# A change to a kernel

A Trainium2 kernel in raw Bass. Each change is traced through the code before it is run; then its result is given, and at the end why.

## The inputs

From the reference program:

~~~python
kernel_name = 'mk_seq_preln_d4_jaxref_r8_61da82'
~~~

The reference program's inputs, by name, type and shape:

~~~text
L0_attn_x: float32 [4, 512, 128]
L0_attn_Wq: float32 [128, 128]
L0_attn_Wk: float32 [128, 128]
L0_attn_Wv: float32 [256, 128]
L0_attn_Wg: float32 [256, 128]
L0_attn_Wgk1: float32 [32, 128]
L0_attn_Wgk2: float32 [128, 32]
L0_attn_bgk2: float32 [128]
L0_attn_Wout: float32 [128, 256]
L0_attn_rms_w: float32 [64]
L0_ffn_w_gate: float32 [16, 128]
L0_ffn_w1_e: float32 [16, 64, 128]
L0_ffn_w3_e: float32 [16, 64, 128]
L0_ffn_w2_e: float32 [16, 128, 64]
L0_ffn_w1_s: float32 [128, 128]
L0_ffn_w3_s: float32 [128, 128]
L0_ffn_w2_s: float32 [128, 128]
L1_attn_q_a: float32 [16, 128, 64]
L1_attn_q_b: float32 [16, 64, 8]
L1_attn_k_a: float32 [16, 128, 64]
L1_attn_k_b: float32 [16, 64, 8]
L1_attn_v_w: float32 [128, 128]
L1_attn_v_b: float32 [128]
L1_attn_o_w: float32 [128, 128]
L1_attn_o_b: float32 [128]
L1_ffn_up: float32 [8, 256, 128]
L1_ffn_gate: float32 [8, 256, 128]
L1_ffn_down: float32 [8, 128, 256]
L1_ffn_router: float32 [8, 128]
L1_ffn_w_up_s: float32 [256, 128]
L1_ffn_w_gate_s: float32 [256, 128]
L1_ffn_w_down_s: float32 [128, 256]
L2_attn_ln1_g: float32 [128]
L2_attn_ln1_b: float32 [128]
L2_attn_ln2_g: float32 [128]
L2_attn_ln2_b: float32 [128]
L2_attn_ca_sub_w: float32 [2, 384, 128]
L2_attn_ca_Wl_w: float32 [1, 2]
L2_attn_ca_W_w: float32 [384, 128]
L2_attn_ca_B_w: float32 [384, 128]
L2_attn_ca_sub_b: float32 [2, 384]
L2_attn_ca_Wl_b: float32 [1, 2]
L2_attn_ca_W_b: float32 [384]
L2_attn_ca_B_b: float32 [384]
L2_attn_cp_sub_w: float32 [2, 128, 128]
L2_attn_cp_Wl_w: float32 [1, 2]
L2_attn_cp_W_w: float32 [128, 128]
L2_attn_cp_B_w: float32 [128, 128]
L2_attn_cp_sub_b: float32 [2, 128]
L2_attn_cp_Wl_b: float32 [1, 2]
L2_attn_cp_W_b: float32 [128]
L2_attn_cp_B_b: float32 [128]
L2_attn_cf_sub_w: float32 [2, 512, 128]
L2_attn_cf_Wl_w: float32 [1, 2]
L2_attn_cf_W_w: float32 [512, 128]
L2_attn_cf_B_w: float32 [512, 128]
L2_attn_cf_sub_b: float32 [2, 512]
L2_attn_cf_Wl_b: float32 [1, 2]
L2_attn_cf_W_b: float32 [512]
L2_attn_cf_B_b: float32 [512]
L2_attn_cm_sub_w: float32 [2, 128, 512]
L2_attn_cm_Wl_w: float32 [1, 2]
L2_attn_cm_W_w: float32 [128, 512]
L2_attn_cm_B_w: float32 [128, 512]
L2_attn_cm_sub_b: float32 [2, 128]
L2_attn_cm_Wl_b: float32 [1, 2]
L2_attn_cm_W_b: float32 [128]
L2_attn_cm_B_b: float32 [128]
L2_ffn_w1_w: float32 [512, 128]
L2_ffn_w1_s: float32 [512]
L2_ffn_w2_w: float32 [512, 128]
L2_ffn_w2_s: float32 [512]
L2_ffn_h1_w: float32 [512, 512]
L2_ffn_h1_s: float32 [512]
L2_ffn_h2_w: float32 [512, 512]
L2_ffn_h2_s: float32 [512]
L2_ffn_w3_w: float32 [128, 512]
L2_ffn_w3_s: float32 [128]
L3_attn_Wq: float32 [1024, 128]
L3_attn_bq: float32 [1024]
L3_attn_Wk: float32 [1024, 128]
L3_attn_bk: float32 [1024]
L3_attn_Wv: float32 [1024, 128]
L3_attn_bv: float32 [1024]
L3_attn_Wo: float32 [128, 1024]
L3_attn_bo: float32 [128]
L3_ffn_wg: float32 [128, 8]
L3_ffn_w1: float32 [8, 128, 512]
L3_ffn_b1: float32 [8, 512]
L3_ffn_w2: float32 [8, 512, 128]
L3_ffn_b2: float32 [8, 128]
~~~

## The kernel

This version passes the check below. Parts that the changes do not touch are left out, as marked.

~~~python
from contextlib import ExitStack
import concourse.bass as bass
from concourse import mybir
import numpy as np
STAGES = (0, 1, 2, 3, 4, 5, 6, 7)
ALU = mybir.AluOpType
ACT = mybir.ActivationFunctionType
AX = mybir.AxisListType
F32 = mybir.dt.float32
F32R = mybir.dt.float32r
BF16 = mybir.dt.bfloat16
U32 = mybir.dt.uint32
P = 128
B, S, D = 4, 512, 128
# ... lines 15 to 36 left out
    def wait(self, n=None):
# ... lines 38 to 43 left out
class Shared:
    def __init__(self, nc, ctx, weights, extra):
        self.nc, self.weights, self.extra = nc, weights, extra
        self.x = ctx.enter_context(nc.sbuf_tensor("x_resid", [P, NT, D], F32))
# ... lines 48 to 56 left out
        if 3 in weights:
            self.fields_cleared = ctx.enter_context(nc.semaphore("fields_cleared"))
            self.sorted_put = ctx.enter_context(nc.semaphore("sorted_rows_put"))
            self.sorted_stored = ctx.enter_context(nc.semaphore("sorted_y_stored"))
# ... lines 61 to 106 left out
class LayerNorm:
# ... lines 108 to 150 left out
    def scaled(self, dve, c):
        dve.wait_ge(self.s_rstd, c + 1)
        if c >= 2 and self.keep is None:
            dve.wait_ge(self.s_T, c - 1)
        for i in range(TPC):
            t = c * TPC + i
            self.sh.nc.vector.tensor_scalar(self.xn_tile(c, i), self.src[:, t, :], self.mv[:, t, 0:1],
                                            self.rstd[:, t:t + 1], ALU.subtract, ALU.mult).then_inc(self.s_xn, 1)
# ... lines 159 to 188 left out
    def copied(self, act, c, ps=None):
        nc = self.sh.nc
        act.wait_ge(self.s_T, c + 1)
        dst, ps = self.sh.xnT[:, c * S:(c + 1) * S], self.ps[c % 2][:, :] if ps is None else ps
        if self.split and self.affine:
            nc.scalar.activation(self.hi[:, c * S:(c + 1) * S], ps, ACT.Identity, bias=self.affine[1],
                                 scale=self.affine[0]).then_inc(self.s_hi, 1)
        elif self.split:
            nc.scalar.copy(self.hi[:, c * S:(c + 1) * S], ps).then_inc(self.s_hi, 1)
        if self.affine:
            last = nc.scalar.activation(dst, ps, ACT.Identity, bias=self.affine[1], scale=self.affine[0])
        else:
            last = nc.scalar.copy(dst, ps)
        last.then_inc(self.ready, 1)
# ... lines 203 to 210 left out
    def scalar(self, act):
        for c in range(B):
            self.copied(act, c)
# ... lines 214 to 220 left out
    def scalar(self, which=None):
# ... lines 222 to 228 left out
def ranks(nc, st, rank, s, before, gt, eq, parts=(0, 1, 2)):
# ... lines 230 to 252 left out
def gated_linear_attention(sh, stage, heads=4, dk=32, dv=64, rank=32, gate_norm=32.0, rms_eps=1e-5):
# ... lines 254 to 259 left out
    with ExitStack() as ctx:
# ... lines 261 to 265 left out
        ln = LayerNorm(sh, ctx, tag, [ps_o[:, 0, :], ps_o[:, 1, :]])
# ... lines 267 to 300 left out
        s_y, s_x = sem("y_ready"), sem("x_updated")
# ... lines 302 to 336 left out
        def emptied(job):
# ... lines 338 to 344 left out
            return [({"gk": s_gk, "z": s_z, "b": s_bs, "kd": s_kd, "y": s_x}[what], c + 1 + sum(job[2:]))]
# ... lines 346 to 417 left out
        def _(pe):
# ... lines 419 to 534 left out
            def project_out(c):
# ... lines 536 to 542 left out
                last.then_inc(s_y, 1)
# ... lines 544 to 549 left out
            def project_half(k):
# ... lines 551 to 557 left out
                last.then_inc(s_y, 1)
# ... lines 559 to 591 left out
        def _(act):
# ... lines 593 to 661 left out
            def turned_o(c):
                act.wait_ge(s_ogT, c + 1)
                if c:
                    act.wait_ge(s_y, c)
                for k in range(2):
                    nc.scalar.copy(ogT[:, k, :], ps_o[:, k, :]).then_inc(s_ogTs, 1)
            def turned_half(k):
                act.wait_ge(s_ogT, B + k)
                if k == 0:
                    act.wait_ge(s_y, B - 1)
# ... lines 672 to 674 left out
            ln.copied(act, 0)
            project(0)
            ln.copied(act, 1)
# ... lines 678 to 684 left out
            ln.copied(act, 2)
            ln.copied(act, 3)
# ... lines 687 to 714 left out
        def _(dve):
# ... lines 716 to 745 left out
            def scaled(c, levels):
                q, k = qT[:, c % 2, :], kT[:, c % 2, :]
                for n in levels:
                    dve.wait_ge(s_fac, c * NF + n + 1)
                    if n == 0:
                        dve.wait_ge(s_qk, (c + 1) * 2)
                        dve.wait_ge(s_qx[c % 2], (c // 2 + 1) * heads * 16)
                        if c == 0:
                            dve.wait_ge(s_cleared, 3)
                    if c and n <= FAR:
                        dve.wait_ge(s_round, ROUNDS * (c - 1) + 2)
                    if c and n > FAR:
                        dve.wait_ge(s_round, ROUNDS * (c - 1) + 2 + n - FAR)
                    m = GLA_LEVELS[n]
                    f = blocks(fac[:, n, :], m)
                    last = nc.vector.tensor_tensor(blocks(zkq[:, n, :], m)[:, :, 0:m], f[:, :, 0:m], blocks(k, m)[:, :, 0:m],
                                                   MUL)
                    if n < FAR:
                        last = nc.vector.tensor_tensor(blocks(zkq[:, n, :], m)[:, :, m:], f[:, :, m:], blocks(q, m)[:, :, m:],
                                                       MUL)
                    else:
                        last = nc.vector.tensor_tensor(
                            zq[:, n - FAR, :, :].rearrange("p h (n u) -> p h n u", u=m),
                            f[:, :, m:].unsqueeze(1).broadcast_to([P, heads, S // (2 * m), m]),
                            qx[:, c % 2, :, :].rearrange("p h (n u) -> p h n u", u=2 * m)[:, :, :, m:], MUL)
                    last.then_inc(s_zkq, 1)
# ... lines 772 to 847 left out
            def residual(c):
                dve.wait_ge(s_y, c + 1)
                nc.vector.tensor_tensor(sh.x[:, tiles(c), :], sh.x[:, tiles(c), :],
                                        odd_bank("y", c).rearrange("p (t d) -> p t d", t=TPC), ADD).then_inc(s_x, 1)
# ... lines 852 to 869 left out
            def residual_half(k):
                dve.wait_ge(s_y, B + k)
                ts = slice((B - 1) * TPC + k * TPC // 2, (B - 1) * TPC + (k + 1) * TPC // 2)
                nc.vector.tensor_tensor(sh.x[:, ts, :], sh.x[:, ts, :],
                                        odd_bank("y", B - 1, k).rearrange("p (t d) -> p t d", t=TPC)[:, two(k), :],
                                        ADD).then_inc(s_x, 1)
            ln.stats_of(dve, 0)
            ln.scaled(dve, 0)
# ... lines 878 to 880 left out
            ln.scaled(dve, 1)
# ... lines 882 to 885 left out
            for c in range(2, B):
                ln.scaled(dve, c)
            values(0)
            near_first(0)
            scaled(0, range(2))
            gate_input(1)
            scaled(0, range(2, NL))
            scaled_all(0)
            log_decay(1)
            for c in range(B):
# ... lines 896 to 900 left out
                if c + 1 < B:
                    scaled(c + 1, range(3))
                if c + 2 < B:
                    gate_input(c + 2)
                if c + 1 < B:
                    scaled(c + 1, range(3, NL))
# ... lines 907 to 925 left out
def route_groups(nc, st, part, s, comb, before, gt, eq, small, groups=4, top_groups=2, top=4):
# ... lines 927 to 962 left out
def routed_ffn(sh, stage, n_exp, f_exp, f_shared, score_func, route, part_steps):
# ... lines 964 to 970 left out
    with ExitStack() as ctx:
# ... lines 972 to 980 left out
        ln = LayerNorm(sh, ctx, tag, [ps_comb[0], ps_yT], split=True)
# ... lines 982 to 999 left out
        before = sb("before", [P, n_exp, n_exp], BF16)
# ... lines 1001 to 1009 left out
        s_down, s_yT, s_turned, s_x = sem("down_done"), sem("yT_copied"), sem("y_turned"), sem("x_updated")
# ... lines 1011 to 1057 left out
        def _(pe):
# ... lines 1059 to 1090 left out
            def turn_parts(c):
# ... lines 1092 to 1094 left out
                if c >= 2:
                    pe.wait_ge(s_x, c - 1)
# ... lines 1097 to 1140 left out
        def _(act):
            act.wait_ge(sh.wsem[stage], 16)
            split.scalar(range(2))
            ln.copied(act, 0)
# ... lines 1145 to 1147 left out
            for later in range(1, B):
                ln.copied(act, later)
# ... lines 1150 to 1179 left out
        def _(dve):
            nc.vector.memset(parts_wide[:, :, :], 0.0).then_inc(s_zero, 1)
            def route_part(c, part):
                st = Steps(dve, s_route, c * route_steps + sum(part_steps[:part]), part_steps[part])
                if part < n_parts - 1:
                    route(nc, st, part, scores[:, tiles(c), :], comb[:, :, :], before, gt, eq, small)
                else:
                    split3(nc.vector, st, [parts[:, :, k, :] for k in range(3)], comb[:, :, :],
                           [rest[:, k, :, :] for k in range(2)])
                st.end()
            def update(c):
                dve.wait_ge(s_turned, c + 1)
                nc.vector.tensor_tensor(sh.x[:, tiles(c), :], sh.x[:, tiles(c), :],
                                        ps_route[:, :].rearrange("p (t d) -> p t d", t=TPC), ALU.add).then_inc(s_x, 1)
            ln.stats_of(dve, 0)
            ln.stats_of(dve, 1)
            ln.scaled(dve, 0)
            ln.stats_of(dve, 2)
            ln.scaled(dve, 1)
            dve.wait_ge(s_pick, 4)
            nc.vector.tensor_copy(sel[:, :, :].rearrange("p u f -> p (u f)").rearrange("p (e f) -> p e f", e=n_exp),
                                  pick[:, :].unsqueeze(2).broadcast_to([P, n_exp, f_exp])).then_inc(s_sel, 1)
            ln.low_part(dve, 0)
            ln.stats_of(dve, 3)
            dve.wait_ge(s_zero, 1)
            dve.wait_ge(s_before, 2)
            dve.wait_ge(s_scores, 1)
            for part in range(n_parts):
                route_part(0, part)
                if part < 2:
                    ln.scaled(dve, 2 + part)
            for n in range(total):
                c, u = divmod(n, units)
                dve.wait_ge(s_silu, n + 1)
                if n >= DEEP:
                    dve.wait_ge(s_lo, n - DEEP + 1)
                if u < n_shared:
                    nc.vector.tensor_tensor(hidden[:, n % DEEP, :], silu[:, n % 2, :], ps_up[n % 2][:, :],
                                            ALU.mult).then_inc(s_hidden, 1)
                else:
                    nc.vector.tensor_tensor(gated[:, n % 2, :], silu[:, n % 2, :], ps_up[n % 2][:, :],
                                            ALU.mult).then_inc(s_gated, 1)
                    dve.wait_ge(s_gated, gated_before(n) + 1)
                    nc.vector.tensor_tensor(hidden[:, n % DEEP, :], gated[:, n % 2, :], ps_comb[n % 2][:, :],
                                            ALU.mult).then_inc(s_hidden, 1)
                if c == 0 and units - B + 1 <= u:
                    ln.low_part(dve, u - units + B)
                if c + 1 < B and 1 <= u <= n_parts:
                    if n == 1:
                        dve.wait_ge(s_scores, 2)
                    dve.wait_ge(s_partsT, c + 1)
                    route_part(c + 1, u - 1)
                if u == LAG + 1 and c >= 1:
                    update(c - 1)
            update(B - 1)
def sorted_ffn(sh, stage, n_exp=8, f_exp=256, f_shared=256):
    nc, w, tag = sh.nc, sh.w(stage), f"s{stage}"
# ... lines 1237 to 1242 stand in the diff
        sem = lambda m: sh.sem(f"{tag}_{m}")
        bank = lambda m: ctx.enter_context(nc.psum_tensor(f"{tag}_ps_{m}", [P, S], F32))
        ps_t = [bank(f"turned{i}") for i in range(2)]
        ps_gu = [bank(f"gate_up{i}") for i in range(2)]
        ps_h = [bank(f"hidden{i}") for i in range(2)]
        ps_route, ps_y = bank("route"), bank("y")
        ps_out = [ps_route, ps_y]
        xn = sb("xn", [P, NT, D + 1])
        ln = LayerNorm(sh, ctx, tag, ps_t, keep=xn[:, :, 0:D])
        ones, tri = sb("ones", [P, P], BF16), sb("tri", [P, P], BF16)
        before = sb("before", [P, n_exp, n_exp])
        AT_RUN, AT_LIMIT = n_exp, 2 * n_exp
        AT_J = AT_LIMIT + n_exp * NT
        AT_ROW = AT_J + J
        AT_SPARE = AT_ROW + J
        AT_TOKEN = AT_SPARE + J
        numbers_i = sb("numbers_int", [P, AT_TOKEN + NT], mybir.dt.int32)
        numbers = sb("numbers", [P, AT_TOKEN])
        top, best = sb("top", [P, TPC]), sb("best", [P, TPC])
        val = sb("val", [P, TPC, n_exp])
        chosen = sb("chosen", [P, NT, n_exp], BF16)
        slot_of, picked = sb("slot_of", [P, TPC, n_exp]), sb("picked", [P, TPC, n_exp])
        where, idx = sb("where", [P, NT]), sb("idx", [P, NT], U32)
        filled, n_tiles = sb("filled", [P, n_exp, NT]), sb("n_tiles", [P, n_exp])
        ahead, first = sb("ahead", [P, n_exp, n_exp]), sb("first_tile", [P, n_exp])
        step = sb("row_step", [P, n_exp])
        past, moved = sb("past", [P, J, n_exp - 1]), sb("moved", [P, J, n_exp - 1])
        table, table_i = sb("table", [P, 2, J]), sb("table_int", [P, 2, J], mybir.dt.int32)
        silu_s, hid_s = sb("shared_silu", [P, n_sh, S]), sb("shared_hidden", [P, 2, n_sh, S])
        rows, rowsT = sb("rows", [P, RING, D + 1]), sb("rowsT", [P, 3, P])
        place_i = sb("place_int", [P, J], U32)
        silu_e, hid_e = sb("silu", [P, 2, f_exp]), sb("hidden", [P, 2, f_exp])
        hidT = sb("hiddenT", [P, 2, f_exp])
        y = sb("y", [P, J, D])
        back = sb("back", [P, NT, D])
        run = numbers[:, AT_RUN:AT_LIMIT]
        s_const, s_before, s_int, s_number = sem("constants_made"), sem("before_made"), sem("numbers_made"), sem("numbers_ready")
        s_route = sem("route_steps")
        s_logits, s_chosen, s_count = sem("logits_ready"), sem("choices_ready"), sem("counts_ready")
        s_idx, s_table, s_put = sem("idx_ready"), sem("table_ready"), sh.sorted_put
        s_up, s_silu, s_hid = sem("shared_gate_up_ready"), sem("shared_silu_ready"), sem("shared_hidden_ready")
        s_sdown, s_x = sem("shared_down_done"), sem("x_updated")
        s_rows = [sem(f"rows_loaded{i}") for i in range(RING)]
        s_turn, s_rowsT, s_gu = sem("rows_transposed"), sem("rowsT_ready"), sem("gate_up_ready")
        s_esilu, s_hide, s_hturn, s_hidT = sem("silu_ready"), sem("hidden_ready"), sem("hidden_transposed"), sem("hiddenT_ready")
        s_down, s_y, s_placed, s_out = sem("down_done"), sem("y_ready"), sem("places_ready"), sh.sorted_stored
        s_back = [sem(f"rows_back{c}") for c in range(B)]
        block = ctx.enter_context(nc.Block())
        def ps_logits(c):
            return ps_t[c % 2][:, 0:n_each].rearrange("p (t e) -> p t e", t=TPC)
        def ps_count(c):
            return (ps_y, ps_route)[c % 2][:, 0:n_each + n_exp]
        @block.sync
        def _(sp):
            sh.load_next(sp, stage)
            sp.wait_ge(s_table, 1)
# ... lines 1299 to 1302 left out
            for j in range(J):
# ... lines 1304 to 1307 left out
            sp.wait_ge(s_out, 16 * J)
# ... lines 1309 to 1311 left out
        @block.gpsimd
        def _(pool):
            part = lambda at, n: numbers_i[:, at:at + n]
            nc.gpsimd.iota(part(0, n_exp), pattern=[[-1, n_exp]], base=n_exp, channel_multiplier=0).then_inc(s_int, 1)
            nc.gpsimd.iota(part(AT_RUN, n_exp), pattern=[[T, n_exp]], base=0, channel_multiplier=0).then_inc(s_int, 1)
            nc.gpsimd.iota(part(AT_TOKEN, NT), pattern=[[P, NT]], base=0, channel_multiplier=1).then_inc(s_int, 1)
            ln.rstd_of(pool, 0)
            nc.gpsimd.iota(part(AT_LIMIT, n_exp * NT), pattern=[[T, n_exp], [P, NT]], base=0,
                           channel_multiplier=0).then_inc(s_int, 1)
            nc.gpsimd.iota(part(AT_J, J), pattern=[[1, J]], base=0, channel_multiplier=0).then_inc(s_int, 1)
            nc.gpsimd.iota(part(AT_ROW, J), pattern=[[P, J]], base=0, channel_multiplier=0).then_inc(s_int, 1)
            nc.gpsimd.iota(part(AT_SPARE, J), pattern=[[P, J]], base=T, channel_multiplier=1).then_inc(s_int, 1)
            nc.gpsimd.memset(ones[:, :], 1.0).then_inc(s_const, 1)
            nc.gpsimd.memset(tri[:, :], 1.0).then_inc(s_const, 1)
            ln.rstd_of(pool, 1)
            pool.wait_ge(s_const, 2)
            nc.gpsimd.affine_select(out=tri[:, :], in_=tri[:, :], compare_op=ALU.is_gt, fill=0.0, base=0,
                                    pattern=[[1, P]], channel_multiplier=-1).then_inc(s_const, 1)
            ln.rstd_of(pool, 2)
            make_before(nc, pool, before, n_exp, s_before)
            ln.rstd_of(pool, 3)
            pool.wait_ge(sh.fields_cleared, 16 * SORT_CLEARS)
            for c in range(B):
                pool.wait_ge(s_idx, c + 1)
                for t in range(c * TPC, (c + 1) * TPC):
                    nc.gpsimd.indirect_dma_start(sh.by_expert, bass.IndirectOffsetOnAxis(ap=idx[:, t:t + 1], axis=0),
                                                 xn[:, t, :], None).then_inc(s_put, 16)
            for j in range(J):
                pool.wait_ge(s_placed, j + 1)
                pool.wait_ge(s_y, j + 1)
                nc.gpsimd.indirect_dma_start(sh.by_token, bass.IndirectOffsetOnAxis(ap=place_i[:, j:j + 1], axis=0),
                                             y[:, j, :], None).then_inc(s_out, 16)
        @block.tensor
        def _(pe):
            pe.wait_ge(sh.wsem[stage], 16)
            def logits(c):
                pe.wait_ge(ln.ready, c + 1)
                for i in range(TPC):
                    at = (c * TPC + i) * P
                    last = nc.tensor.matmul(ps_logits(c)[:, i, :], sh.xnT[:, at:at + P], w["router"], start=True, stop=True)
                last.then_inc(s_logits, 1)
            def count(c):
                pe.wait_ge(s_chosen, c + 1)
                if c == 0:
                    pe.wait_ge(s_const, 3)
                if c >= 2:
                    pe.wait_ge(s_idx, c - 1)
                ps, n = ps_count(c), n_each
                flat = chosen[:, tiles(c), :].rearrange("p t e -> p (t e)")
                nc.tensor.matmul(ps[:, 0:n], tri[:, :], flat, start=True, stop=False, skip_group_check=True)
                for i in range(1, TPC):
                    nc.tensor.matmul(ps[:, i * n_exp:n], ones[:, :], flat[:, 0:n - i * n_exp], start=False,
                                     stop=(i == TPC - 1), skip_group_check=True)
                for i in range(TPC):
                    last = nc.tensor.matmul(ps[:, n:n + n_exp], ones[:, :], flat[:, i * n_exp:(i + 1) * n_exp],
                                            start=(i == 0), stop=(i == TPC - 1), skip_group_check=True)
# ... lines 1368 to 1381 stand in the diff
                                                w["down"][:, f * P:(f + 1) * P], start=(f == 0 and i == 0),
                                                stop=(f == n_sh - 1), skip_group_check=True)
                last.then_inc(s_sdown, 1)
            for c in range(2):
# ... lines 1386 to 1409 stand in the diff
                table_i[0:1, 0, :], engines=[mybir.EngineType.PE], min_val=0, max_val=(n_exp - 1) * WIDE,
                skip_runtime_bounds_check_because="each is the number of experts that lie before, times their width")
            def turn(j):
                pe.wait_ge(s_rows[j % RING], 16 * (j // RING + 1))
                pe.wait_ge(*((s_rowsT, j - 1) if j >= 2 else (s_chosen, B)))
# ... lines 1415 to 1421 stand in the diff
                pe.wait_ge(s_hide, j + 1)
                if j >= 2:
                    pe.wait_ge(s_hidT, j - 1)
                for f in range(n_f):
                    last = nc.tensor.transpose(ps_h[j % 2][:, f * P:(f + 1) * P], hid_e[:, j % 2, f * P:(f + 1) * P],
                                               sh.ident[:, :])
                last.then_inc(s_hturn, 1)
            def down(j):
                pe.wait_ge(s_hidT, j + 1)
# ... lines 1431 to 1437 stand in the diff
                                            w_f[:, bass.ds(at[j], D)], start=(f == 0), stop=(f == n_f - 1))
                last.then_inc(s_down, 1)
            turn(0)
            turn(1)
            for j in range(J + 2):
                if j < J:
                    gate_up(j)
                if j + 2 < J:
                    turn(j + 2)
                if j >= 2:
# ... lines 1448 to 1453 stand in the diff
                act.wait_ge(s_up, c * n_sh + f + 1)
                nc.scalar.activation(silu_s[:, f, :], (ps_gu, ps_h)[f][0][:, :], ACT.Silu).then_inc(s_silu, 1)
            def take_rows(j):
                act.wait_ge(s_turn, j + 1)
# ... lines 1458 to 1470 stand in the diff
            take_rows(1)
            for j in range(J + 2):
                if j < J:
                    act.wait_ge(s_gu, j + 1)
                    nc.scalar.activation(silu_e[:, j % 2, :], ps_gu[j % 2][:, 0:f_exp], ACT.Silu).then_inc(s_esilu, 1)
                if j + 2 < J:
                    take_rows(j + 2)
# ... lines 1478 to 1483 stand in the diff
            wide = lambda a: a.unsqueeze(2).broadcast_to([P, a.shape[1], n_exp])
            every = lambda a, n: a.unsqueeze(1).broadcast_to([P, n] + list(a.shape[1:]))
            desc, limit = numbers[:, 0:n_exp], numbers[:, AT_LIMIT:AT_J].rearrange("p (e t) -> p e t", e=n_exp)
            of_j, row_j, spare = numbers[:, AT_J:AT_ROW], numbers[:, AT_ROW:AT_SPARE], numbers[:, AT_SPARE:]
            def choose(c):
                dve.wait_ge(s_logits, c + 1)
                st.then(nc.vector.tensor_reduce(top[:, :], ps_logits(c), AX.X, ALU.max))
                st.then(nc.vector.tensor_tensor(val[:, :, :], ps_logits(c), wide(top[:, :]), ALU.is_equal))
                st.then(nc.vector.tensor_tensor(val[:, :, :], val[:, :, :], every(desc, TPC), ALU.mult))
                st.then(nc.vector.tensor_reduce(best[:, :], val[:, :, :], AX.X, ALU.max))
                nc.vector.tensor_tensor(chosen[:, tiles(c), :], val[:, :, :], wide(best[:, :]),
                                        ALU.is_equal).then_inc(s_chosen, 1)
            def give_slots(c):
                dve.wait_ge(s_count, c + 1)
                within = ps_count(c)[:, 0:n_each].rearrange("p (t e) -> p t e", t=TPC)
                st.then(nc.vector.tensor_tensor(slot_of[:, :, :], within, every(run, TPC), ALU.add))
                st.did(nc.vector.tensor_tensor(picked[:, :, :], slot_of[:, :, :], chosen[:, tiles(c), :], ALU.mult))
                nc.vector.tensor_tensor(run, run, ps_count(c)[:, n_each:], ALU.add).then_inc(s_number, 1)
                st.wait()
                st.then(nc.vector.tensor_reduce(where[:, tiles(c)], picked[:, :, :], AX.X, ALU.add))
                nc.vector.tensor_copy(idx[:, tiles(c)], where[:, tiles(c)]).then_inc(s_idx, 1)
                dve.wait_ge(s_number, 3 + c)
            def tables():
                st.then(nc.vector.tensor_tensor(filled[:, :, :], run.unsqueeze(2).broadcast_to([P, n_exp, NT]), limit,
                                                ALU.is_gt))
                st.then(nc.vector.tensor_reduce(n_tiles[:, :], filled[:, :, :], AX.X, ALU.add))
                dve.wait_ge(s_before, 2)
                st.then(nc.vector.tensor_tensor(ahead[:, :, :], every(n_tiles[:, :], n_exp), before[:, :, :], ALU.mult))
                st.did(nc.vector.tensor_scalar(step[:, :], n_tiles[:, :], float(-P), float(T), ALU.mult, ALU.add))
                st.then(nc.vector.tensor_reduce(first[:, :], ahead[:, :, :], AX.X, ALU.add))
                st.then(nc.vector.tensor_tensor(past[:, :, :], every(first[:, 1:], J),
                                                of_j.unsqueeze(2).broadcast_to([P, J, n_exp - 1]), ALU.is_le))
                st.did(nc.vector.tensor_tensor(moved[:, :, :], past[:, :, :], every(step[:, 0:n_exp - 1], J), ALU.mult))
                st.then(nc.vector.tensor_reduce(table[:, 0, :], past[:, :, :], AX.X, ALU.add))
                st.did(nc.vector.tensor_scalar(table[:, 0, :], table[:, 0, :], float(WIDE), None, ALU.mult))
                st.then(nc.vector.tensor_reduce(table[:, 1, :], moved[:, :, :], AX.X, ALU.add))
                st.end()
                nc.vector.tensor_tensor(table[:, 1, :], table[:, 1, :], row_j, ALU.add).then_inc(s_number, 1)
                dve.wait_ge(s_number, 3 + B)
                nc.vector.tensor_copy(table_i[:, :, :], table[:, :, :]).then_inc(s_table, 1)
            def shared_hidden(c, f):
                dve.wait_ge(s_silu, c * n_sh + f + 1)
                if c >= 2:
                    dve.wait_ge(s_sdown, c - 1)
                nc.vector.tensor_tensor(hid_s[:, c % 2, f, :], silu_s[:, f, :], (ps_gu, ps_h)[f][1][:, :],
                                        ALU.mult).then_inc(s_hid, 1)
            def add_shared(c):
                dve.wait_ge(s_sdown, c + 1)
                nc.vector.tensor_tensor(sh.x[:, tiles(c), :], sh.x[:, tiles(c), :],
                                        ps_y[:, :].rearrange("p (t d) -> p t d", t=TPC), ALU.add).then_inc(s_x, 1)
            ln.stats_of(dve, 0)
            ln.stats_of(dve, 1)
            ln.scaled(dve, 0)
            ln.stats_of(dve, 2)
            ln.scaled(dve, 1)
            ln.stats_of(dve, 3)
            dve.wait_ge(s_int, 7)
            nc.vector.tensor_copy(numbers[:, :], numbers_i[:, 0:AT_TOKEN]).then_inc(s_number, 1)
            nc.vector.tensor_copy(xn[:, :, D], numbers_i[:, AT_TOKEN:]).then_inc(s_number, 1)
            dve.wait_ge(s_number, 2)
# ... lines 1544 to 1566 stand in the diff
                    dve.wait_ge(s_rows[j % RING], 16 * (j // RING + 1))
                    nc.vector.tensor_tensor(place_i[:, j:j + 1], rows[:, j % RING, D:D + 1], spare[:, j:j + 1],
                                            ALU.min).then_inc(s_placed, 1)
                    dve.wait_ge(s_esilu, j + 1)
                    if j >= 2:
                        dve.wait_ge(s_hturn, j - 1)
                    nc.vector.tensor_tensor(hid_e[:, j % 2, :], silu_e[:, j % 2, :], ps_gu[j % 2][:, f_exp:],
                                            ALU.mult).then_inc(s_hide, 1)
                if j >= 1:
                    dve.wait_ge(s_hturn, j)
# ... lines 1577 to 1582 stand in the diff
                                        ALU.add).then_inc(s_x, 1)
def ternary_ffn(sh, stage, hid=512):
    nc, w, tag = sh.nc, sh.w(stage), f"s{stage}"
    n = hid // P
    with ExitStack() as ctx:
        sb = lambda m, shape, dt=F32: ctx.enter_context(nc.sbuf_tensor(f"{tag}_{m}", shape, dt))
        sem = lambda m: sh.sem(f"{tag}_{m}")
        bank = lambda m, shape=(P, S): ctx.enter_context(nc.psum_tensor(f"{tag}_{m}", list(shape), F32))
        ps_a = [bank(f"a{i}") for i in range(2)]
        ps_b = [bank(f"b{i}") for i in range(2)]
        ps_y = [bank(f"y{i}", (P, TPC, D)) for i in range(2)]
        ps_t = [bank(f"t{i}") for i in range(2)]
        ln = LayerNorm(sh, ctx, tag, ps_t, split=True)
        wt = [w[name].rearrange("p (k o) -> p k o", k=n) for name in ("h1", "h2")]
        split = SplitWeights(sh, ctx, tag, [w["w1"], w["w2"]] + [m[:, k, :] for m in wt for k in range(n)])
        silu = sb("silu", [P, 2, S])
        h0 = sb("h0", [P, n, S])
        h1 = sb("h1", [P, n, S])
        h2 = sb("h2", [P, n, S])
        w3s = sb("w3_scaled", [P, n, D])
        s_w3 = sem("w3_scaled_done")
        s_up, s_silu, s_h0 = sem("gate_up_ready"), sem("silu_ready"), sem("h0_ready")
        s_p1, s_h1, s_p2, s_h2 = sem("h1_summed"), sem("h1_ready"), sem("h2_summed"), sem("h2_ready")
        hi, lo = ([sb(f"h{i}_{m}", [P, n, S], F32R) for i in range(2)] for m in ("hi", "lo"))
        s_hi, s_lo = ([sem(f"h{i}_{m}_ready") for i in range(2)] for m in ("hi", "lo"))
        s_y, s_x = sem("y_summed"), sem("x_updated")
        clear = 7 in sh.weights
        if clear:
            empty = sb("empty_slots", [P, SLOTS7 // P, D + 1])
            empty_i = sb("empty_int", [P, SLOTS7 // P], mybir.dt.int32)
        s_empty = sem("empty_slots_made")
        block = ctx.enter_context(nc.Block())
        @block.sync
        def _(sp):
            sh.load_next(sp, stage)
            if clear:
                sp.wait_ge(s_empty, 3)
                sp.dma_start(sh.disp[0:SLOTS7].rearrange("(p r) d -> p r d", p=P), empty[:, :, :]).then_inc(
                    sh.slots_cleared, 16)
                sp.dma_start(sh.outs[0:2 * T].rearrange("(p r) d -> p r d", p=P), empty[:, :, 0:D]).then_inc(
                    sh.slots_cleared, 16)
                sp.wait_ge(sh.slots_cleared, 32)
        @block.gpsimd
        def _(pool):
            ln.rstd_of(pool, 0)
            split.gpsimd(pool, range(2 + n))
            for c in range(B):
                if c == 2 and clear:
                    nc.gpsimd.iota(empty_i[:, :], pattern=[[1, SLOTS7 // P]], base=T,
                                   channel_multiplier=SLOTS7 // P).then_inc(s_empty, 1)
                    nc.gpsimd.memset(empty[:, :, 0:D], 0.0).then_inc(s_empty, 1)
                    pool.wait_ge(s_empty, 2)
                    nc.gpsimd.tensor_copy(empty[:, :, D], empty_i[:, :]).then_inc(s_empty, 1)
                if c + 1 < B:
                    ln.rstd_of(pool, c + 1)
                for i, h in enumerate((h0, h1)):
                    if c == 0 and i == 1:
# ... lines 1640 to 1645 left out
        def _(pe):
            pe.sem_inc(s_p1, 1)
            pe.sem_inc(s_y, 1)
# ... lines 1649 to 1651 left out
            for c in range(B):
# ... lines 1653 to 1688 left out
                pe.wait_ge(s_x, 1 + c)
# ... lines 1690 to 1695 left out
                last.then_inc(s_y, 1)
        @block.scalar
        def _(act):
            act.wait_ge(sh.wsem[stage], 16)
            split.scalar(range(2))
            ln.copied(act, 0)
            split.scalar(range(2, 2 + n))
            for c in range(B):
# ... lines 1704 to 1707 left out
                if c + 1 < B:
                    ln.copied(act, c + 1)
                if c == 0:
                    split.scalar(range(2 + n, 2 + 2 * n))
                for s_sum, first, ps, out, scale, s_out in ((s_p1, 1, ps_a, h1, w["h1_s"], s_h1),
                                                            (s_p2, 0, ps_b, h2, w["h2_s"], s_h2)):
                    for f in range(n):
                        act.wait_ge(s_sum, first + c * n + f + 1)
                        if s_out is s_h2 and f == 0:
                            act.wait_ge(s_y, 1 + c)
# ... lines 1718 to 1720 left out
        def _(dve):
            dve.sem_inc(s_h0, 1)
            dve.sem_inc(s_x, 1)
            ln.stats_of(dve, 0)
            ln.scaled(dve, 0)
# ... lines 1726 to 1733 left out
            for c in range(B):
                for f in range(n):
# ... lines 1736 to 1743 left out
                    if f == 0 and c + 1 < B:
                        ln.scaled(dve, c + 1)
# ... lines 1746 to 1752 left out
                dve.wait_ge(s_y, 1 + c + 1)
                nc.vector.tensor_tensor(sh.x[:, tiles(c), :], sh.x[:, tiles(c), :], ps_y[0][:, :, :],
                                        ALU.add).then_inc(s_x, 1)
# ... lines 1756 to 1784 left out
def causal_plan():
    plan, total = [], B * QUADS
    for q in range(-3, total + 4):
        for name, lag, part in TEMPLATE:
# ... lines 1789 to 1793 left out
            elif name in ("v", "v_done") and g == 0 or name in ("oT", "oT_done", "y", "y_done") and g == QUADS - 1:
                plan.append((name, c))
            elif name not in ("v", "v_done", "oT", "oT_done", "y", "y_done"):
                plan.append((name, q - lag))
    return plan
def causal_attention(sh, stage, ctx, ln, probs, p1, p2, po, pm, wst, qk_bias, s_wst, wv, wo, v_bias, o_bias, scale,
# ... lines 1800 to 1825 left out
    s_oT, s_oTs, s_y, s_x = sem("o_transposed"), sem("oT_in_sbuf"), sem("y_ready"), sem("x_updated")
# ... lines 1827 to 1831 left out
    def emptied(item):
# ... lines 1833 to 1835 left out
        return {"maxT": s_sub, "v": s_v32, "oT": s_oTs, "y": s_x}[what], n + 1
# ... lines 1837 to 1842 left out
    def _(pool):
# ... lines 1844 to 1863 left out
        for q in range(B * QUADS):
            for r in range(EXPS):
# ... lines 1866 to 1869 left out
                elif r < 4:
# ... lines 1871 to 1877 left out
        if hs is not None:
            for c in range(B):
                ts = slice(c * TPC, (c + 1) * TPC)
                pool.wait_ge(s_x, c + 1)
                nc.gpsimd.tensor_tensor(sh.x[:, ts, :], sh.x[:, ts, :], hs[:, ts, :], ALU.add)
    @block.tensor
    def _(pe):
# ... lines 1885 to 1965 left out
        def project_out(item):
# ... lines 1967 to 1971 left out
            last.then_inc(s_y, 1)
        for item in plan:
            if item[0] in ("q", "k"):
                project(item)
            elif item[0] == "v":
                pe.wait_ge(s_ones, 2)
                values(item)
            elif item[0] == "max":
                scores_for_max(*item[1:])
            elif item[0] == "maxT":
                max_transposes(item)
            elif item[0] == "exp":
                scores_less_max(*item[1:])
            elif item[0] == "pv":
                pv(*item[1:])
            elif item[0] == "turn":
                turn(item[1])
            elif item[0] == "oT":
                turn_out(item)
            elif item[0] == "y":
                project_out(item)
    @block.scalar
    def _(act):
        before_scalar(act)
        act.wait_ge(s_setup, SETUP)
        for item in plan:
# ... lines 1998 to 2007 left out
            elif item[0] == "exp_done":
# ... lines 2009 to 2022 left out
            elif item[0] == "pv_done":
                act.wait_ge(s_pv, item[1] + 1)
                nc.scalar.copy(oq[:, :], po[:, :]).then_inc(s_oq, 1)
            elif item[0] == "oT_done":
# ... lines 2027 to 2029 left out
    def _(dve):
# ... lines 2031 to 2058 left out
        for item in plan:
# ... lines 2060 to 2066 left out
            elif item[0] == "v_done":
# ... lines 2068 to 2075 left out
            elif item[0] == "max":
# ... lines 2077 to 2088 left out
            elif item[0] == "less":
# ... lines 2090 to 2093 left out
            elif item[0] == "norm":
# ... lines 2095 to 2105 left out
            elif item[0] == "y_done":
                d = item[1]
                dve.wait_ge(s_y, d + 1)
                dve.wait_ge(s_bias, d + 1)
                ts = slice(d * TPC, (d + 1) * TPC)
                nc.vector.tensor_tensor(resid[:, ts, :], resid[:, ts, :],
                                        pm[:, :].rearrange("p (t d) -> p t d", t=TPC), ALU.add).then_inc(s_x, 1)
# ... lines 2113 to 2123 left out
        ln = LayerNorm(sh, ctx, tag, p1, split=True)
# ... lines 2125 to 2164 left out
def generated_attention(sh, stage):
    nc, w, tag = sh.nc, sh.w(stage), f"s{stage}"
    width = sum(n for _, n in L2_SEGMENTS)
    with ExitStack() as ctx:
# ... lines 2169 to 2178 left out
        ln = LayerNorm(sh, ctx, tag, p1, src=sh.hs, affine=(w["ln1_g"], w["ln1_b"]), split=True)
# ... lines 2180 to 2190 left out
        def params_vector(dve):
# ... lines 2192 to 2195 left out
            for c in range(2):
                ln.scaled(dve, c)
# ... lines 2198 to 2203 left out
            ln.scaled(dve, 2)
# ... lines 2205 to 2209 left out
            ln.scaled(dve, 3)
            dve.wait_ge(s_gen, 2)
        def tanh_scalar(act):
# ... lines 2213 to 2222 left out
            ln.copied(act, 0)
# ... lines 2224 to 2227 left out
            for c in range(1, B):
                ln.copied(act, c)
# ... lines 2230 to 2261 left out
def generated_mlp(sh, stage, hid=512):
# ... lines 2263 to 2265 left out
    with ExitStack() as ctx:
# ... lines 2267 to 2272 left out
        ln = LayerNorm(sh, ctx, tag, ps_t, src=sh.hs, affine=(w["ln2_g"], w["ln2_b"]))
        h = sb("h", [P, 4, S])
        s_h, s_gelu, s_y, s_x, s_bias = (sem("h_summed"), sem("h_ready"), sem("y_summed"), sem("x_updated"),
# ... lines 2276 to 2287 left out
        def _(pe):
            pe.sem_inc(s_y, 1)
            ln.turned(pe, 0)
            for c in range(B):
# ... lines 2292 to 2298 left out
                pe.wait_ge(s_x, 1 + c)
# ... lines 2300 to 2305 left out
                last.then_inc(s_y, 1)
        @block.scalar
        def _(act):
            act.sem_inc(s_gelu, 4)
            ln.copied(act, 0)
            for c in range(B):
                for f in range(n):
                    act.wait_ge(s_h, c * n + f + 1)
                    if f == 0:
                        act.wait_ge(s_y, 1 + c)
                    nc.scalar.activation(h[:, f, :], ps_h[f][:, :], ACT.Gelu_apprx_tanh,
                                         bias=gen["cf_b"][:, f:f + 1]).then_inc(s_gelu, 1)
                    if f == 1 and c + 1 < B:
                        ln.copied(act, c + 1)
        @block.vector
        def _(dve):
            dve.sem_inc(s_x, 1)
            ln.stats_of(dve, 0)
            for c in range(B):
                if c + 1 < B:
                    ln.stats_of(dve, c + 1)
                ln.scaled(dve, c)
            for c in range(B):
                dve.wait_ge(s_bias, c + 1)
                dve.wait_ge(s_y, 1 + c + 1)
                nc.vector.tensor_tensor(sh.x[:, tiles(c), :], sh.x[:, tiles(c), :], ps_y[0][:, :, :],
                                        ALU.add).then_inc(s_x, 1)
# ... lines 2333 to 2338 left out
def full_plan(pairs):
    total = B * pairs
    v_of = {2: (0, 1), 3: (2, 3), 4: (4,), 5: (5,), 6: (6,), 7: (7,)}
    plan = [("stats", 0), ("scaled", 0), ("ln", 0), ("proj", 0, 0), ("proj", 0, 1), ("max", 0, 0), ("max", 0, 1)]
    plan += [("proj", 1, 0), ("max", 0, 2), ("proj", 1, 1), ("max", 0, 3), ("v", 0, 0), ("maxT", 0), ("max", 1, 0)]
    plan += [("v", 0, 1), ("max", 1, 1)]
    for g in range(total + 1):
# ... lines 2346 to 2354 left out
        plan += [("stats", c + 1)] * (more and n == 0) + [("scaled", c + 1)] * (more and n == 1)
# ... lines 2356 to 2362 left out
def full_attention(sh, stage, heads=16, dh=64):
# ... lines 2364 to 2367 left out
    with ExitStack() as ctx:
# ... lines 2369 to 2375 left out
        ln = LayerNorm(sh, ctx, tag)
# ... lines 2377 to 2401 left out
        s_y, s_x, s_bias = sem("y_summed"), sem("x_updated"), sem("o_bias_added")
# ... lines 2403 to 2409 left out
        def emptied(item):
# ... lines 2411 to 2419 left out
            return s_x, TPC * item[1] + item[2] + 1
# ... lines 2421 to 2470 left out
        def _(pe):
# ... lines 2472 to 2481 left out
            for item in plan:
# ... lines 2483 to 2485 left out
                elif what == "proj":
# ... lines 2487 to 2494 left out
                elif what == "v":
# ... lines 2496 to 2503 left out
                elif what == "max":
# ... lines 2505 to 2516 left out
                elif what == "maxT":
# ... lines 2518 to 2522 left out
                elif what == "sc":
# ... lines 2524 to 2540 left out
                elif what == "pv":
# ... lines 2542 to 2556 left out
                elif what == "sum":
# ... lines 2558 to 2567 left out
                elif what == "out":
# ... lines 2569 to 2574 left out
                    last.then_inc(s_y, 1)
        @block.scalar
        def _(act):
# ... lines 2578 to 2581 left out
            for item in plan:
# ... lines 2583 to 2587 left out
                elif what == "proj":
# ... lines 2589 to 2593 left out
                elif what == "maxT":
# ... lines 2595 to 2602 left out
                elif what == "v":
# ... lines 2604 to 2609 left out
                elif what == "sc":
# ... lines 2611 to 2617 left out
        def _(dve):
            for item in plan:
# ... lines 2620 to 2622 left out
                elif what == "ln":
# ... lines 2624 to 2627 left out
                elif what == "scaled":
# ... lines 2629 to 2631 left out
                    ln.scaled(dve, item[1])
# ... lines 2633 to 2641 left out
                elif what == "proj":
# ... lines 2643 to 2649 left out
                elif what == "max":
# ... lines 2651 to 2657 left out
                elif what == "recip":
# ... lines 2659 to 2664 left out
                elif what == "norm":
# ... lines 2666 to 2669 left out
                    if c and n == 0:
                        dve.wait_ge(s_y, TPC * c)
                    nc.vector.tensor_tensor(oT[:, n, :], po, recip[:, :], ALU.mult).then_inc(s_norm, 1)
                elif what == "out":
                    _, c, i = item
                    t = c * TPC + i
                    dve.wait_ge(s_y, t + 1)
                    dve.wait_ge(s_bias, c + 1)
                    nc.vector.tensor_tensor(sh.x[:, t, :], sh.x[:, t, :], pj[fills[item] % 2][:, 0:D],
                                            ALU.add).then_inc(s_x, 1)
def dispatched_ffn(sh, stage, n_exp=8, hid=512, top=2):
# ... lines 2681 to 2687 left out
    with ExitStack() as ctx:
# ... lines 2689 to 2699 left out
        ln = LayerNorm(sh, ctx, tag, ps_t, keep=xn[:, :, 0:D])
# ... lines 2701 to 2709 left out
        before = sb("before", [P, n_exp, n_exp])
# ... lines 2711 to 2742 left out
        s_route, s_idx, s_second = sem("route_steps"), sem("first_idx_ready"), sem("second_idx_ready")
        s_put, s_rows, s_turn, s_rowsT = sem("rows_put"), [sem(f"rows_loaded{i}") for i in range(3)], sem("rows_transposed"), sem("rowsT_ready")
        s_up, s_hidden, s_down, s_y = sem("up_done"), sem("hidden_ready"), sem("down_done"), sem("y_ready")
        s_out, s_x = [sem(f"y_stored{i}") for i in range(2)], sem("x_steps")
# ... lines 2747 to 2770 left out
        def _(pool):
# ... lines 2772 to 2789 left out
            for c in range(B):
                pool.wait_ge(s_idx, c + 1)
# ... lines 2792 to 2796 left out
            for e in range(n_exp):
                pool.wait_ge(s_placed, e + 1)
                pool.wait_ge(s_y, e + 1)
# ... lines 2800 to 2803 left out
        def _(pe):
# ... lines 2805 to 2814 left out
            def count(c):
# ... lines 2816 to 2818 left out
                if c >= 2:
                    pe.wait_ge(s_idx, c - 1)
# ... lines 2821 to 2852 left out
            def down(e):
                pe.wait_ge(s_hidden, (e + 1) * n_up)
                if e >= 2:
                    pe.wait_ge(s_y, e - 1)
# ... lines 2857 to 2874 left out
        def _(act):
            act.wait_ge(sh.wsem[stage], 16)
            for c in range(B):
                ln.copied(act, c)
# ... lines 2879 to 2894 left out
        def _(dve):
# ... lines 2896 to 2930 left out
            def give_slots(c):
# ... lines 2932 to 2937 left out
                keep(ts, 0).then_inc(s_idx, 1)
# ... lines 2939 to 2943 left out
            ln.scaled(dve, 0)
# ... lines 2945 to 2953 left out
            ln.scaled(dve, 1)
# ... lines 2955 to 2957 left out
            for c in range(B):
# ... lines 2959 to 2961 left out
                if c + 2 < B:
                    ln.scaled(dve, c + 2)
# ... lines 2964 to 2988 left out
            for e in range(n_exp):
# ... lines 2990 to 2995 left out
                nc.vector.tensor_tensor(y[:, e % 2, :, :], ps_y[e % 2][:, :].rearrange("p (t d) -> p t d", t=n_slot),
                                        b2[:, e * D:(e + 1) * D].unsqueeze(1).broadcast_to([P, n_slot, D]),
                                        ALU.add).then_inc(s_y, 1)
            at.end()
            for n, u in enumerate(g * GROUP + i for g in groups for i in range(GROUP)):
                if u % GROUP == 0:
                    dve.wait_ge(s_back[u // GROUP], 16)
                if u >= NT:
                    dve.wait_ge(s_x, n - GROUP + 1)
                nc.vector.scalar_tensor_tensor(out=sh.x[:, u % NT, :], in0=back[:, u, :], scalar=gate[:, u:u + 1],
                                               in1=sh.x[:, u % NT, :], op0=ALU.mult, op1=ALU.add).then_inc(s_x, 1)
ROUTE_DISPATCH_STEPS = 96
def program(nc, x_in, weights, extra, out):
    with ExitStack() as ctx:
        sh = Shared(nc, ctx, weights, extra)
        sem = lambda n: ctx.enter_context(nc.semaphore(n))
        s_x, s_zero, s_id, s_half, s_out = (sem("x_loaded"), sem("ident_cleared"), sem("ident_made"),
                                            sem("mhalf_made"), sem("x_stored"))
        with nc.Block() as block:
            @block.sync
            def _(sp):
                for c in range(B):
                    sp.dma_start(sh.x[:, c * TPC:(c + 1) * TPC, :],
                                 x_in[c].rearrange("(t p) d -> p t d", p=P)).then_inc(s_x, 16)
                sh.load_weights(sp, list(weights)[0])
                sp.wait_ge(s_x, 16 * B)
# ... lines 3022 to 3143 left out
~~~

## The check

Each version is built for the chip and then run in the instruction-level simulator with its race detector on. The run must end, and the outputs must be finite and agree with the reference within bounds. A version can fail by a data race, a semaphore race, a deadlock, NaN or inf, wrong values, a read of memory that it has not written, or a refusal by the build. The simulator fills memory that was never written with NaN and refuses most reads of bytes that still belong to an earlier tile.

## Change 1, to the kernel above

~~~diff
--- before.py
+++ after.py
@@ -1237,6 +1237,7 @@
     n_f, n_sh = f_exp // P, f_shared // P
     assert n_f == 2 and n_sh == 2
     J, WIDE, RING = SORT_TILES, 3 * f_exp, 6
+    EARLY = B - 2
     n_each = n_exp * TPC
     with ExitStack() as ctx:
         sb = lambda m, shape, dt=F32: ctx.enter_context(nc.sbuf_tensor(f"{tag}_{m}", shape, dt))
@@ -1368,14 +1369,19 @@
                 last.then_inc(s_count, 1)
             def shared_up(c, f):
                 pe.wait_ge(ln.ready, c + 1)
-                if c:
+                if c == EARLY:
+                    pe.wait_ge(*((s_hide, J), (s_hidT, J))[f])
+                elif c:
                     pe.wait_ge(s_hid, (c - 1) * n_sh + f + 1)
                 for m, ps in zip(("gate", "up"), (ps_gu, ps_h)[f]):
                     last = nc.tensor.matmul(ps[:, :], w[m][:, f * P:(f + 1) * P], sh.xnT[:, cols(c)], start=True, stop=True)
                 last.then_inc(s_up, 1)
             def shared_down(c):
                 pe.wait_ge(s_hid, (c + 1) * n_sh)
-                pe.wait_ge(*((s_x, c) if c else (s_idx, B - 1)))
+                if c == EARLY:
+                    pe.wait_ge(s_y, J - 1)
+                else:
+                    pe.wait_ge(*((s_x, c) if c else (s_idx, B - 1)))
                 for i in range(TPC):
                     for f in range(n_sh):
                         last = nc.tensor.matmul(ps_y[:, i * P:(i + 1) * P], hid_s[:, c % 2, f, i * P:(i + 1) * P],
@@ -1386,24 +1392,21 @@
                 ln.turned(pe, c)
                 logits(c)
             count(0)
-            shared_up(0, 0)
             pe.wait_ge(s_chosen, 1)
             ln.turned(pe, 2)
             logits(2)
             count(1)
-            shared_up(0, 1)
             pe.wait_ge(s_chosen, 2)
             ln.turned(pe, 3)
             logits(3)
             count(2)
-            shared_up(1, 0)
+            for f in range(n_sh):
+                shared_up(0, f)
             count(3)
-            shared_down(0)
-            shared_up(1, 1)
-            shared_down(1)
-            for c in range(2, B):
-                for f in range(n_sh):
-                    shared_up(c, f)
+            for c in range(EARLY):
+                if c + 1 < EARLY:
+                    for f in range(n_sh):
+                        shared_up(c + 1, f)
                 shared_down(c)
             pe.wait_ge(s_table, 1)
             _, at = nc.values_load_multi_w_load_instructions(
@@ -1415,7 +1418,7 @@
                 nc.tensor.transpose(ps_t[j % 2][:, 0:P], rows[:, j % RING, 0:D], sh.ident[:, :]).then_inc(s_turn, 1)
             def gate_up(j):
                 pe.wait_ge(s_rowsT, j + 1)
-                pe.wait_ge(*((s_hide, j - 1) if j >= 2 else (s_hid, B * n_sh)))
+                pe.wait_ge(*((s_hide, j - 1) if j >= 2 else (s_hid, EARLY * n_sh)))
                 nc.tensor.matmul(ps_gu[j % 2][:, :], rowsT[:, j % 3, :], w["experts"][:, bass.ds(at[j], 2 * f_exp)],
                                  start=True, stop=True).then_inc(s_gu, 1)
             def turn_hidden(j):
@@ -1431,7 +1434,7 @@
                 if j >= 2:
                     pe.wait_ge(s_y, j - 1)
                 else:
-                    pe.wait_ge(*((s_idx, B), (s_x, B))[j])
+                    pe.wait_ge(*((s_idx, B), (s_x, EARLY))[j])
                 for f in range(n_f):
                     w_f = w["experts"][:, 2 * f_exp + f * P:]
                     last = nc.tensor.matmul(ps_out[j % 2][:, 0:D], hidT[:, j % 2, f * P:(f + 1) * P],
@@ -1448,6 +1451,12 @@
                     down(j - 2)
                 if 1 <= j <= J:
                     turn_hidden(j - 1)
+            for c in range(EARLY, B):
+                for f in range(n_sh):
+                    shared_up(c, f)
+                if c > EARLY:
+                    shared_down(c - 1)
+            shared_down(B - 1)
         @block.scalar
         def _(act):
             def shared_silu(c, f):
@@ -1458,13 +1467,9 @@
                 if j >= 3:
                     act.wait_ge(s_gu, j - 2)
                 nc.scalar.copy(rowsT[:, j % 3, :], ps_t[j % 2][:, 0:P]).then_inc(s_rowsT, 1)
-            ln.copied(act, 0)
-            ln.copied(act, 1)
-            shared_silu(0, 0)
-            ln.copied(act, 2)
-            shared_silu(0, 1)
-            ln.copied(act, 3)
-            for c in range(1, B):
+            for c in range(B):
+                ln.copied(act, c)
+            for c in range(EARLY):
                 for f in range(n_sh):
                     shared_silu(c, f)
             take_rows(0)
@@ -1478,6 +1483,9 @@
                 if j >= 2:
                     act.wait_ge(s_down, j - 1)
                     nc.scalar.copy(y[:, j - 2, :], ps_out[j % 2][:, 0:D]).then_inc(s_y, 1)
+            for c in range(EARLY, B):
+                for f in range(n_sh):
+                    shared_silu(c, f)
         @block.vector
         def _(dve):
             st = Steps(dve, s_route, 0, B * 7 + 10)
@@ -1544,23 +1552,20 @@
             choose(0)
             ln.scaled(dve, 2)
             give_slots(0)
+            ln.scaled(dve, 3)
             choose(1)
-            shared_hidden(0, 0)
-            ln.scaled(dve, 3)
             give_slots(1)
             choose(2)
-            shared_hidden(0, 1)
             give_slots(2)
             choose(3)
+            for f in range(n_sh):
+                shared_hidden(0, f)
             give_slots(3)
             tables()
-            for f in range(n_sh):
-                shared_hidden(1, f)
-            add_shared(0)
-            add_shared(1)
-            for c in range(2, B):
-                for f in range(n_sh):
-                    shared_hidden(c, f)
+            for c in range(EARLY):
+                if c + 1 < EARLY:
+                    for f in range(n_sh):
+                        shared_hidden(c + 1, f)
                 add_shared(c)
             for j in range(J + 1):
                 if j < J:
@@ -1577,6 +1582,12 @@
                     if j >= 3:
                         dve.wait_ge(s_down, j - 2)
                     nc.vector.tensor_copy(hidT[:, (j - 1) % 2, :], ps_h[(j - 1) % 2][:, 0:f_exp]).then_inc(s_hidT, 1)
+            for c in range(EARLY, B):
+                for f in range(n_sh):
+                    shared_hidden(c, f)
+                if c > EARLY:
+                    add_shared(c - 1)
+            add_shared(B - 1)
             for c in range(B):
                 dve.wait_ge(s_back[c], 16)
                 nc.vector.tensor_tensor(sh.x[:, tiles(c), :], sh.x[:, tiles(c), :], back[:, tiles(c), :],
~~~

### Trace

1. Hunks in order.
- `EARLY = B - 2` is added, so EARLY = 2.
- `shared_up` at c == 2 waits `s_hide`/`s_hidT` ≥ J. `shared_down` at c == 2 waits `s_y` ≥ J-1. Banks are `ps_gu`, `ps_h`, `ps_y`.
- The PE prologue is reordered. Only shared blocks 0 and 1 run before the table load.
- `gate_up` for j < 2 waits `s_hid` ≥ 4. `down(1)` waits `s_x` ≥ 2.
- After the tile loop PE gains shared blocks 2 and 3.
- ScalarE does four `copied`, then four silus early and four after its loop (`silu_s`).
- VectorE moves `scaled(3)`, `shared_hidden` and `add_shared`. Blocks 2 and 3 now sit after the tile loop and directly before the final `back` additions into `sh.x`.

2. Can the prologue deadlock? PE runs count(0), turned/logits 2, count(1), turned/logits 3, count(2), up(0,0), up(0,1), count(3). VectorE runs choose(0), scaled(2), give_slots(0), scaled(3), choose(1), give_slots(1), choose(2), give_slots(2), choose(3), shared_hidden(0,0..1), give_slots(3). give_slots(0) needs count(0), which needs `s_chosen` 1. `scaled(3)` has no `s_T` wait because `keep` is set. count(2) needs `s_chosen` 3 and `s_idx` 1, both produced without shared work. shared_hidden(0,0) needs silu(0,0), whose ScalarE predecessors are the four copies, satisfied once turned(3) has run. up(0,f) has no `s_hid` wait at c = 0. count(3) needs `s_idx` 2 and `s_chosen` 4, both issued earlier on VectorE. No cycle appears.

3. Banks in the early part. up(0,0) is the first writer of `ps_gu`, up(0,1) of `ps_h`. up(1,f) waits `s_hid` ≥ f+1, the reader of the same pair. shared_down(0) waits `s_idx` ≥ 3, so give_slots(2) has read `ps_y`; count(3) is in `ps_route`, a different bank. shared_down(1) waits `s_x` ≥ 1, which add_shared(0) gives. VectorE runs shared_hidden(1,0), (1,1), add_shared(0), add_shared(1), matching PE's up(1,*), down(0), down(1).

4. Tile loop entry. gate_up(0) and gate_up(1) wait `s_hid` ≥ 4. The increments are (0,0)=1, (0,1)=2, (1,0)=3, (1,1)=4, so both shared readers of `ps_gu` and `ps_h` are finished, and with them the readers of `silu_s`. down(0) waits `s_idx` ≥ 4, covering give_slots(3) on `ps_route`. down(1) waits `s_x` ≥ 2, covering add_shared(1) on `ps_y`. The reduced constants match the increments.

5. Loop exit, block 2. up(2,0) rewrites both `ps_gu` banks after `s_hide` ≥ J. VectorE's mult J-1 itself waited `s_esilu` ≥ J, so ScalarE's reads are covered. up(2,1) rewrites both `ps_h` banks after `s_hidT` ≥ J; `range(J + 1)` with `if j >= 1` gives exactly J copies. That closes.

6. Does `s_y` ≥ J-1 cover `ps_y` = `ps_out[1]`? J's value is in left-out lines. If J were even, tile J-1 would use `ps_y` and need `s_y` ≥ J. shared_down(2) also waits `s_hid` ≥ 6, which needs silu(2,*), issued on ScalarE behind the `y` copy of tile J-1. ScalarE is strict FIFO by the Trainium skill's PSUM page, so the last copy precedes it for either parity.

7. Block 3. up(3,f) waits `s_hid` ≥ 5+f, given by shared_hidden(2,f). silu(3,f) overwrites `silu_s[f]` only after that up. shared_hidden(2) waits `s_sdown` ≥ 1 and shared_hidden(3) waits ≥ 2, both passed. VectorE runs hidden(2,*), hidden(3,*), add_shared(2), add_shared(3). PE runs up(2,*), up(3,*), down(2), down(3). down(3) waits `s_hid` ≥ 8 and `s_x` ≥ 3, and add_shared(2) gives the 3. The counts and the order fit.

8. Operand lifetimes. `sh.xnT` and the stage weights are read later than before but still inside the same block. No printed line in this stage rewrites `xnT` after `copied(3)`. `hid_s` slots 0 and 1 are guarded by `s_sdown`. The count of `st` steps is unchanged, since choose and give_slots are only moved.

9. Neighbours of the added VectorE instructions. add_shared(3) writes `sh.x[:, tiles(3), :]` with `then_inc(s_x, 1)`, raising `s_x` to 4. The final loop follows: `dve.wait_ge(s_back[c], 16)`, then `nc.vector.tensor_tensor(sh.x[:, tiles(c), :], sh.x[:, tiles(c), :], back[:, tiles(c), :], ...)`. At c = 3 it reads and rewrites what add_shared(3) wrote. Which wait orders them? For tiles(2), add_shared(2) raises `s_x` to 3, down(3) waits on it, and add_shared(3) waits `s_sdown` ≥ 4, so VectorE sees it complete. For tiles(0) and (1), `s_x` ≥ 2 in down(1) reaches VectorE through `s_down`. For tiles(3), nothing waits `s_x` ≥ 4 before the read.

10. Could `s_back[3]` supply it? The loads back follow `sp.wait_ge(s_out, 16 * J)`, which depends on `s_placed` and `s_y`, none of which depends on add_shared(3). In the old code `down(1)` waited `(s_x, B)`, and VectorE later waited `s_down`, so all four additions were ordered. The change to `(s_x, EARLY)` removed that chain for block 3.

11. Does VectorE queue order suffice? The Trainium skill's VectorE page says the DRAIN does not make a same-engine read-after-write safe, and that a semaphore or one intervening DVE op removes the measured staleness. Three additions, c = 0..2, intervene here, so silicon would probably return right values. A race detector asks for an ordering edge, however. The passing code waits for such edges even at a distance: `dve.wait_ge(s_x, n - GROUP + 1)` in `dispatched_ffn`, with several additions between, and `dve.wait_ge(s_zero, 1)` for a memset issued long before.

12. Weighing. Deadlock, banks, counts and slots all close. The fault left is the unordered write and read/rewrite of `sh.x[:, tiles(3), :]` by add_shared(3) and the final addition at c = 3. It is present on every schedule. The forecast is a reported data race; the remaining doubt is whether the detector accepts queue order at that distance.

Verdict before the run: it fails with a data race (chance of passing: 24 in 100).

### Result

The version failed with a data race.

~~~text
RaceCondition: Single-core race (core 0)
READ(x_resid) without proper synchronization with prior op WRITE(x_resid) which is DVE instruction #1361, but this READ is only synchronized with DVE instructions through #1360.
Prior Instruction I-8623 : DVE TensorTensor wait:S[s3_shared_down_done]>=4 out=[dt.float32@x_resid_set+1536:[[2048, 128], [1, 512]]] in=[dt.float32@x_resid_set+1536:[[2048, 128], [1, 512]], dt.float32@s3_ps_y_set:[[512, 128], [1, 512]]] op=AluOpType.add  update:S[s3_x_updated]++1
Current Instruction I-8631 : DVE TensorTensor wait:S[s3_rows_back3]>=16 out=[dt.float32@x_resid_set+1536:[[2048, 128], [1, 512]]] in=[dt.float32@x_resid_set+1536:[[2048, 128], [1, 512]], dt.float32@s3_back_set+1536:[[2048, 128], [1, 512]]] op=AluOpType.add  update:S[s3_x_updated]++1
~~~

## Trying a fix

Step 9 of the trace found this: I-8623 (DVE #1361) is add_shared(3), ending in s3_x_updated++1; I-8631 is the c = 3 back addition, synchronized only through #1360. A repair can supply a VectorE wait for s_x at B before that read, keeping `down(1)` at EARLY.

~~~diff
--- before.py
+++ after.py
@@ -1589,4 +1589,5 @@
                     add_shared(c - 1)
             add_shared(B - 1)
+            dve.wait_ge(s_x, B)
             for c in range(B):
                 dve.wait_ge(s_back[c], 16)
~~~

Each add_shared raises s_x once, so B is reached exactly when add_shared(3) completes, and the wait orders all four blocks before the back additions. Their own increments of s_x follow the wait on VectorE, so they cannot satisfy it or race it. Nothing that add_shared(3) needs lies behind the wait, so no deadlock arises. The reported read was in the last addition of the stage, which leaves little room for a hidden fault there. Chance of passing: 95 in 100.

The patched version passed the check.

The run confirms that waiting for `s_x` at B ends the reported race and that no second fault that the check reports stood behind it; the patched version was not run on a chip. The patch cures the fault and keeps the whole move. It also holds the `back` additions at c = 0 to 2 until the last shared addition is complete, which the report does not ask for.

## Why change 1 failed

The rule behind the message: a VectorE read of what VectorE itself wrote needs a wait that covers the write or an explicit drain, and queue order does not count as either. Before the change `down(1)` waited `(s_x, B)`, and a later `s_down` wait brought all four shared additions to VectorE in order. After it `add_shared(3)` stands behind the tile loop, and no wait on VectorE covers its increment before the `back` addition at c = 3.

On a chip harm is unclear: the Trainium skill's VectorE page measures stale reads between consecutive VectorE ops, yet says one intervening op removes them, and three additions stand between here. Not run.

The trace in hindsight. The forecast was right. Step 9 decided it by asking which wait orders the final addition at c = 3, and step 10 excluded `s_back[3]` and named the lost `(s_x, B)` chain. The result settles step 12's doubt: queue order at a distance of three intervening additions does not satisfy the detector. Step 6 left J's parity to lines not printed but closed for either parity. The patched version passed, so no fault was left in what steps 2 to 8 closed that the check reports. Step 11's guess that silicon "would probably return right values" stays open, not run.

To carry over. When work on an engine is moved past a loop whose cross-engine waits used to order it, check that each later read of its output on that same engine still has a semaphore wait or an explicit drain covering the last write, particularly where a wait count was lowered in the same change.
